# A change to a kernel

A Trainium2 kernel in raw Bass. Each change is traced through the code before it is run; then its result is given, and at the end why.

## The inputs

The reference program's inputs, by name, type and shape:

~~~text
x: float32 [4, 512, 128]
ctx_768: float32 [4, 77, 96]
mask_BxS2_bk0: bool [4, 77]
L0_xattn_ln_x_g: float32 [96]
L0_xattn_ln_x_b: float32 [96]
L0_xattn_ln_l_g: float32 [128]
L0_xattn_ln_l_b: float32 [128]
L0_xattn_qn_g: float32 [64]
L0_xattn_kn_g: float32 [64]
L0_xattn_Wq: float32 [128, 128]
L0_xattn_Wkv: float32 [256, 96]
L0_xattn_Wlkv: float32 [256, 128]
L0_xattn_Wo: float32 [128, 128]
L0_xattn_bo: float32 [128]
L0_ffn_W: float32 [8, 128, 128]
L0_ffn_b: float32 [8, 128]
L0_ffn_Wg: float32 [128, 8]
L0_ffn_bg: float32 [8]
~~~

## The kernel

This version passes the check below. Parts that the changes do not touch are left out, as marked.

~~~python
from contextlib import ExitStack
import concourse.bass as bass
from concourse import mybir
ALU = mybir.AluOpType
ACT = mybir.ActivationFunctionType
AX = mybir.AxisListType
F32 = mybir.dt.float32
F32R = mybir.dt.float32r
U32 = mybir.dt.uint32
U8 = mybir.dt.uint8
P = 128
LN_EPS = 1e-5
# ... lines 13 to 25 stand in the diff
    V.qkn 1 0   P.kT 1 0   P.qT 1 0   A.KH 1 0   A.QH 1 0   V.KL 1 0   V.QL 1 0
# ... lines 27 to 35 stand in the diff
    P.ctx_kv0 +   A.ctx_kv0 +   P.ctx_kv1 +   A.ctx_kv1 +   V.ctx_ss +   G.ctx_rk +
    P.l2T -1 0   A.l2T -1 0   G.l2L -1 0   P.qkv 1 1   A.qkv 1 1
    P.value 0 1   P.qkv 1 2   A.qkv 1 2   P.gate -1 0   V.logits -1 0   A.gexp -1 0
    P.qkv 1 3   A.qkv 1 3   A.sq 1 0   G.xbo 0 0
    V.ctx_kn +   P.ctx_kT +   A.ctx_KH +   V.ctx_KL +
    P.score 0 3   A.exp 0 3   V.top -1 0   V.ss 1 0   G.rqk 1 0
    P.low -1 0   A.low -1 0   P.value 0 2   P.gateT -1 0   V.wT -1 0   P.high -1 0   V.e23 0 0   P.bias -1 0   V.x2b -1 0
    V.high -1 0   G.sum -1 0   V.split +
    P.score 0 4   A.exp 0 4   V.qkn 1 0   V.esum1 0 0   P.low -1 1   A.low -1 1   P.high -1 1   V.high -1 1   G.sum -1 1
    P.value 0 3   P.kT 1 0   P.qT 1 0   A.KH 1 0   A.QH 1 0   V.KL 1 0   V.QL 1 0
    P.low -1 2   A.low -1 2   P.high -1 2   P.value 0 4   A.oT 0 0   V.esum2 0 0   V.high -1 2   G.sum -1 2
# ... lines 47 to 54 stand in the diff
    P.low -1 1   A.low -1 1   P.high -1 1   V.high -1 1   G.sum -1 1
    P.gateT -1 1   V.wT -1 1   P.bias -1 1   V.x2b -1 1
    P.low -1 2   A.low -1 2   P.high -1 2   V.high -1 2   G.sum -1 2
    P.low -1 3   A.low -1 3   P.high -1 3   V.high -1 3   G.sum -1 3
"""
def schedule(B, T, groups1, groups2):
    names1 = ("stats1", "rstd1", "apply1", "xT", "lnT", "lnL", "sq", "ss", "rqk", "qkn", "kT", "qT", "KH", "QH", "KL", "QL")
    names2 = ("stats2", "rstd2", "apply2", "l2T", "l2L", "gate", "logits", "gexp", "top", "gateT", "wT", "bias", "x2b")
    steps = []
    for period in range(-1, B + 1):
        text = (BEFORE if period < 0 else AFTER if period == B else PERIOD).split()
        while text:
            engine, kind = text.pop(0).split(".")
# ... lines 68 to 80 left out
def build(nc, x, ctx, mask, lxg, lxb, llg, llb, qng, kng, Wq, Wkv, Wlkv, Wo, bo, We, be, Wg, bg, out):
    B, S, C = x.shape
    _, M, CX = ctx.shape
    E = We.shape[0]
    D = qng.shape[0]
    H = C // D
    T = S // P
    KT = T + 1
    SCALE = float(D) ** -0.5
    EH = E // 2
    groups1 = [[(0, T // 2), (T // 2, T)] if i == 0 else [(0, T)] for i in range(B)]
    groups2 = [[(0, T // 2), (T // 2, T)] if i == B - 1 else [(0, T)] for i in range(B)]
    steps = schedule(B, T, groups1, groups2)
    def all1(i):
        return sum(len(g) for g in groups1[:i + 1])
    def all2(i):
        return sum(len(g) for g in groups2[:i + 1])
    def n1(i, g):
        return (all1(i - 1) if i else 0) + g + 1
    def n2(i, g):
# ... lines 101 to 109 stand in the diff
        def sb(name, shape, dt=F32):
            return st.enter_context(nc.sbuf_tensor(name, shape, dt))
        def two(name, shape, dt=F32):
            return [sb(f"{name}{n}", shape, dt) for n in range(2)]
        def sem(name):
            return st.enter_context(nc.semaphore(name))
# ... lines 116 to 118 left out
        maskf = sb("maskf", [B, M])
        rows = sb("rows", [4, P])
        crows = sb("crows", [2, CX])
# ... lines 122 to 125 left out
        Wq_sb = sb("Wq_sb", [P, C])
        Wlkv_sb = sb("Wlkv_sb", [P, 2, C])
        Wkv_sb = sb("Wkv_sb", [P, 2, CX])
        Wo_sb = sb("Wo_sb", [P, C])
        We_sb = sb("We_sb", [P, E, C])
        WeH = sb("WeH", [P, E, C], F32R)
        WeL = sb("WeL", [P, E, C], F32R)
        WqkvH = sb("WqkvH", [P, 3 * C], F32R)
        WqkvL = sb("WqkvL", [P, 3 * C], F32R)
        WctxT = sb("WctxT", [CX, 2 * C])
        WoT = sb("WoT", [P, H, C])
        Wg_sb = sb("Wg_sb", [P, P])
        bias_blk = sb("bias_blk", [P, T, C])
# ... lines 139 to 144 stand in the diff
        gain = sb("gain", [P, 1])
        gprod = sb("gprod", [P, D])
        gmax = sb("gmax", [P, 1])
        shift0 = sb("shift0", [P, 1])
        shift = sb("shift", [P, 1])
        mbias = sb("mbias", [M, B])
        cbias = sb("cbias", [M, B])
# ... lines 152 to 157 left out
        ckv = sb("ckv", [P, B, 2 * C])
# ... lines 159 to 163 left out
        cKH = sb("cKH", [P, B, M], F32R)
        cKL = sb("cKL", [P, B, M], F32R)
# ... lines 166 to 168 left out
        rstd1 = two("rstd1_", [P, T])
# ... lines 170 to 173 left out
        qkv = two("qkv", [P, T, 3 * C])
# ... lines 175 to 179 left out
        KH = two("KH", [P, S], F32R)
        KL = two("KL", [P, S], F32R)
        QH = two("QH", [P, H, S], F32R)
        QL = two("QL", [P, H, S], F32R)
        probs = [[sb(f"probs{n}_{k}", [P, H, S]) for k in range(KT)] for n in range(2)]
# ... lines 185 to 187 left out
        xbo = sb("xbo", [P, T, C])
        rden = sb("rden", [P, T, H])
        x2a = sb("x2a", [P, T, C])
        x2 = two("x2_", [P, T, C])
# ... lines 192 to 195 left out
        rstd2 = two("rstd2_", [P, T])
        l2 = sb("l2", [P, T, C])
        l2T = two("l2T", [P, S])
        l2H = two("l2H", [P, S], F32R)
        l2L = two("l2L", [P, S], F32R)
# ... lines 201 to 211 left out
        er = sb("er", [P, T, E])
        w = two("w", [P, T, E])
        wT = sb("wT", [P, P])
        scaled = two("scaled", [P, EH, C])
        pair = sb("pair", [P, EH // 2, C])
        low = sb("low", [P, C])
# ... lines 218 to 227 stand in the diff
        Wlat_in, Wo_in, Wctx_in, We_in, Wg_in, blk_in = (
            sem("Wlat_in"), sem("Wo_in"), sem("Wctx_in"), sem("We_in"), sem("Wg_in"), sem("blk_in"))
        rows_in, mask_in, gains_in, bias_in, ctx_in = (
            sem("rows_in"), sem("mask_in"), sem("gains_in"), sem("bias_in"), sem("ctx_in"))
        stored = [sem(f"stored{n}") for n in range(B)]
        ident_zeroed, ident_made, half_made, ones_made, iota_made = (
            sem("ident_zeroed"), sem("ident_made"), sem("half_made"), sem("ones_made"), sem("iota_made"))
# ... lines 235 to 241 stand in the diff
            sem("cmv_made"), sem("crstd_made"), sem("cxh_made"), sem("ctxT_done"), sem("cT_made"))
        ckv_done, ckv_made, css_made, crk_made, ckn_made, ckT_done, cKH_made, cKL_made = (
            sem("ckv_done"), sem("ckv_made"), sem("css_made"), sem("crk_made"), sem("ckn_made"), sem("ckT_done"),
            sem("cKH_made"), sem("cKL_made"))
        mv1_made, rstd1_made, xh_made, xT_done, lnT_made, lnL_made = (
            sem("mv1_made"), sem("rstd1_made"), sem("xh_made"), sem("xT_done"), sem("lnT_made"), sem("lnL_made"))
        qkv_done, qkv_made, sq_made, ss_made, rqk_made, qkn_made = (
            sem("qkv_done"), sem("qkv_made"), sem("sq_made"), sem("ss_made"), sem("rqk_made"), sem("qkn_made"))
        kT_done, KH_made, KL_made, qT_done, QH_made, QL_made = (
            sem("kT_done"), sem("KH_made"), sem("KL_made"), sem("qT_done"), sem("QH_made"), sem("QL_made"))
        scores_done, probs_made, O_done, oT_made, e01_made, esum_made = (
            sem("scores_done"), sem("probs_made"), sem("O_done"), sem("oT_made"), sem("e01_made"), sem("esum_made"))
        xbo_made, proj_done, x2_made, mv2_made, rstd2_made, l2_made, l2T_done, l2T_made, l2L_made = (
            sem("xbo_made"), sem("proj_done"), sem("x2_made"), sem("mv2_made"), sem("rstd2_made"), sem("l2_made"),
            sem("l2T_done"), sem("l2T_made"), sem("l2L_made"))
        gate_done, lg_made, lgs_made, eg_made, w_made, gateT_done, wT_made, bias_done, x2b_made = (
            sem("gate_done"), sem("lg_made"), sem("lgs_made"), sem("eg_made"), sem("w_made"), sem("gateT_done"),
            sem("wT_made"), sem("bias_done"), sem("x2b_made"))
        low_done, high_done, scaled_made, acc_made, res_made = (
# ... lines 261 to 266 stand in the diff
            "qT": lambda i, g: (QL_made, n1(i, g)),
            "ctxT": lambda i, n: (cT_made, 1),
            "ctx_kv0": lambda i, n: (ckv_made, 1),
            "ctx_kv1": lambda i, n: (ckv_made, 2),
            "ctx_kT": lambda i, n: (cKL_made, 1),
            "proj": lambda i, t: (x2_made, T * i + t + 1),
# ... lines 273 to 279 left out
        def row(v):
            return v.rearrange("(a d) -> a d", a=1)
        def walk(engine, does):
            for who, kind, i, n in steps:
                if who == engine:
                    does[kind](i, n)
        block = st.enter_context(nc.Block())
        @block.sync
        def _(sp):
            sp.dma_start(x_sb[:, 0], x[0].rearrange("(p t) c -> p t c", t=T)).then_inc(x_in[0], 16)
# ... lines 290 to 297 stand in the diff
            for i in range(1, B):
                sp.dma_start(x_sb[:, i], x[i].rearrange("(p t) c -> p t c", t=T)).then_inc(x_in[i], 16)
            for i in range(B):
                dst = out[i].rearrange("(p t) c -> p t c", t=T)
                if i < B - 1:
                    sp.wait_ge(res_made, T * (i + 1))
                    sp.dma_start(dst, res[i % 2][:]).then_inc(stored[i], 16)
                else:
                    for t in range(T):
                        sp.wait_ge(res_made, T * i + t + 1)
                        sp.dma_start(dst[:, t], res[i % 2][:, t]).then_inc(stored[i], 16)
            for i in range(B):
                sp.wait_ge(stored[i], 16 * (T if i == B - 1 else 1))
        @block.gpsimd
        def _(pool):
            count = [0]
            def step(ins):
                count[0] += 1
                ins.then_inc(pool_step, 1)
                pool.wait_ge(pool_step, count[0])
            pool.memset(ident[:], 0.0).then_inc(ident_zeroed, 1)
            pool.wait_ge(ident_zeroed, 1)
# ... lines 320 to 329 stand in the diff
                pool.wait_ge(mv1_made, n1(i, g))
                pool.wait_ge(half_made, 1)
                step(pool.tensor_scalar(var1[k][:, a:z], mv1[k][:, a:z, 1], 1.0 + LN_EPS, LN_EPS * LN_EPS,
                                        ALU.mult, ALU.add))
                pool.tensor_tensor(rstd1[k][:, a:z], var1[k][:, a:z], half[:, a:z], ALU.pow).then_inc(rstd1_made, 1)
            def lnL_(i, g):
# ... lines 336 to 339 left out
                pool.tensor_tensor(lnL[:, a:z], lnT[:, a:z], lnH[:, a:z].bitcast(F32),
                                   ALU.subtract).then_inc(lnL_made, 1)
# ... lines 342 to 350 left out
            def ctx_rstd_(i, n):
                pool.wait_ge(cmv_made, 1)
                step(pool.tensor_scalar(cvar[:], cmv[:, :, 1], 1.0, LN_EPS, ALU.mult, ALU.add))
                pool.tensor_tensor(crstd[:], cvar[:], half[0:M, 0:B], ALU.pow).then_inc(crstd_made, 1)
            def ctx_rk_(i, n):
                pool.wait_ge(css_made, 1)
# ... lines 357 to 363 stand in the diff
            def xbo_(i, n):
                pool.wait_ge(bias_in, 32)
                pool.wait_ge(x_in[i], 16)
                if i >= 1:
                    pool.wait_ge(x2_made, T * i)
                pool.tensor_tensor(xbo[:], x_sb[:, i], bo_b[:].unsqueeze(1).to_broadcast([P, T, C]),
                                   ALU.add).then_inc(xbo_made, 1)
            def rstd2_(i, g):
# ... lines 372 to 375 left out
                pool.tensor_tensor(rstd2[k][:, a:z], var2[k][:, a:z], half[:, a:z], ALU.pow).then_inc(rstd2_made, 1)
            def l2L_(i, g):
# ... lines 378 to 382 left out
                pool.tensor_tensor(l2L[k][:, a:z], l2T[k][:, a:z], l2H[k][:, a:z].bitcast(F32),
                                   ALU.subtract).then_inc(l2L_made, 1)
            def sum_(i, t):
                n = T * i + t
                pool.wait_ge(scaled_made, n + 1)
                step(pool.tensor_tensor(pair[:], scaled[n % 2][:, 0:EH // 2], scaled[n % 2][:, EH // 2:EH], ALU.add))
                step(pool.tensor_tensor(low[:], pair[:, 0], pair[:, 1], ALU.add))
                pool.wait_ge(acc_made, n + 1)
# ... lines 391 to 416 stand in the diff
            act.dma_start(Wlkv_sb[:], Wlkv.rearrange("(a o) c -> o a c", a=2)).then_inc(Wlat_in, 16)
            act.dma_start(gq_b[:], row(qng).to_broadcast([P, D])).then_inc(gains_in, 16)
            act.dma_start(gk_b[:], row(kng).to_broadcast([P, D])).then_inc(gains_in, 16)
            act.dma_start(Wo_sb[:], Wo).then_inc(Wo_in, 16)
            act.dma_start(Wkv_sb[:], Wkv.rearrange("(a o) c -> o a c", a=2)).then_inc(Wctx_in, 16)
# ... lines 422 to 439 stand in the diff
                act.wait_ge(cols_made, 1)
                if i >= 1:
                    act.wait_ge(qkv_done, T * i)
                    act.wait_ge(lnL_made, all1(i - 1))
                for dst in (lnT, lnH):
                    last = act.activation(dst[:, a:z], ring("xT", i, g)[:, a:z], ACT.Identity, bias=cols[:, 1:2],
                                          scale=cols[:, 0:1])
                last.then_inc(lnT_made, 1)
            def qkv_(i, t):
# ... lines 449 to 451 left out
                act.copy(qkv[i % 2][:, t], ring("qkv", i, t)[:, 0:3 * C]).then_inc(qkv_made, 1)
            def sq_(i, g):
                a, z = groups1[i][g]
                act.wait_ge(qkv_made, T * i + z)
                if i >= 1:
                    act.wait_ge(ss_made, all1(i - 1))
                act.activation(sq[:, a:z], qkv[i % 2][:, a:z, 0:2 * C], ACT.Square).then_inc(sq_made, 1)
            def KH_(i, g):
                a, z = (t * P for t in groups1[i][g])
# ... lines 461 to 467 stand in the diff
                a, z = (t * P for t in groups1[i][g])
# ... lines 469 to 475 stand in the diff
                last.then_inc(QH_made, 1)
            def ctxT_(i, n):
                act.wait_ge(ctxT_done, 1)
                act.activation(cT[:].rearrange("c b m -> c (b m)"), ring("ctxT", 0, 0)[0:CX, 0:B * M], ACT.Identity,
                               bias=ccols[:, 1:2], scale=ccols[:, 0:1]).then_inc(cT_made, 1)
            def ctx_kv_(n):
                act.wait_ge(ckv_done, n + 1)
                act.wait_ge(pads_zeroed, 1)
                act.copy(ckv[0:M, 2 * n:2 * n + 2].rearrange("m b c -> m (b c)"),
                         ring(f"ctx_kv{n}", 0, 0)[0:M, :]).then_inc(ckv_made, 1)
            def ctx_KH_(i, n):
                act.wait_ge(ckT_done, 1)
# ... lines 488 to 508 stand in the diff
                    act.wait_ge(proj_done, T * i)
                act.copy(oT[:], O_ps[:]).then_inc(oT_made, 1)
            def l2T_(i, g):
                a, z = (t * P for t in groups2[i][g])
                k = i % 2
# ... lines 514 to 521 left out
            def gexp_(i, g):
# ... lines 523 to 526 left out
                act.activation(eg[i % 2][:, a:z], lgs[i % 2][:, a:z], ACT.Exp).then_inc(eg_made, 1)
            def low_(i, t):
# ... lines 529 to 533 left out
                ps = ring("low", i, t)[:].rearrange("p (e c) -> p e c", e=EH)
# ... lines 535 to 537 left out
            walk("A", dict(weights=weights_, weights2=weights2_, lnT=lnT_, qkv=qkv_,
                           sq=sq_, KH=KH_, QH=QH_, ctxT=ctxT_, ctx_kv0=lambda i, n: ctx_kv_(0),
                           ctx_kv1=lambda i, n: ctx_kv_(1), ctx_KH=ctx_KH_, exp=exp_, oT=oT_, l2T=l2T_, gexp=gexp_,
                           low=low_))
        @block.vector
        def _(dve):
            count = [0]
            def step(ins):
# ... lines 546 to 558 stand in the diff
            def bounds_(i, n):
                dve.wait_ge(gains_in, 32)
                dve.wait_ge(dve_step, step(dve.tensor_tensor(gprod[:], gq_b[:], gk_b[:], ALU.mult)))
# ... lines 562 to 574 stand in the diff
                dve.tensor_copy(WeH[:], We_sb[:]).then_inc(WeH_made, 1)
                dve.wait_ge(WeH_made, 1)
                dve.tensor_tensor(WeL[:], We_sb[:], WeH[:].bitcast(F32), ALU.subtract).then_inc(WeL_made, 1)
            def stats1_(i, g):
# ... lines 579 to 583 left out
                dve.wait_ge(dve_step, step(last))
# ... lines 585 to 597 left out
            def ss_(i, g):
# ... lines 599 to 602 left out
                dve.tensor_reduce(ss[:, a:z], sq[:, a:z].rearrange("p t (g d) -> p t g d", d=D), AX.X,
                                  ALU.add).then_inc(ss_made, 1)
            def qkn_(i, g):
# ... lines 606 to 610 left out
                dve.tensor_tensor(qkn[:, a:z].rearrange("p t (g d) -> p t g d", d=D),
                                  qkv[i % 2][:, a:z, 0:2 * C].rearrange("p t (g d) -> p t g d", d=D),
                                  rqk[:, a:z].unsqueeze(3).to_broadcast([P, z - a, 2 * H, D]),
                                  ALU.mult).then_inc(qkn_made, 1)
            def KL_(i, g):
                a, z = (t * P for t in groups1[i][g])
                dve.wait_ge(KH_made, n1(i, g))
                dve.scalar_tensor_tensor(KL[i % 2][:, a:z], ring("kT", i, g)[:, a:z], gain[:, 0:1],
                                         KH[i % 2][:, a:z].bitcast(F32), ALU.mult, ALU.subtract).then_inc(KL_made, 1)
# ... lines 620 to 624 left out
                    last = dve.tensor_tensor(QL[i % 2][r, h, a:z], ring("qT", i, g)[r, a:z],
                                             QH[i % 2][r, h, a:z].bitcast(F32), ALU.subtract)
                last.then_inc(QL_made, 1)
            def ctx_stats_(i, n):
# ... lines 629 to 631 left out
                dve.wait_ge(dve_step, step(last))
# ... lines 633 to 641 left out
            def ctx_ss_(i, n):
                dve.wait_ge(ckv_made, 2)
                dve.wait_ge(dve_step, step(dve.tensor_tensor(csq[:], ckv[0:M, :, 0:C], ckv[0:M, :, 0:C], ALU.mult)))
                dve.tensor_reduce(css[:], csq[:].rearrange("m b (h d) -> m (b h) d", d=D), AX.X,
                                  ALU.add).then_inc(css_made, 1)
            def ctx_kn_(i, n):
                dve.wait_ge(crk_made, 1)
                dve.tensor_tensor(ckn[:].rearrange("m b (h d) -> m b h d", d=D),
                                  ckv[0:M, :, 0:C].rearrange("m b (h d) -> m b h d", d=D),
                                  crk[:].rearrange("m (b h) -> m b h", b=B).unsqueeze(3).to_broadcast([M, B, H, D]),
                                  ALU.mult).then_inc(ckn_made, 1)
            def ctx_KL_(i, n):
                dve.wait_ge(cKH_made, 1)
                dve.scalar_tensor_tensor(cKL[:].rearrange("c b m -> c (b m)"), ring("ctx_kT", 0, 0)[:, 0:B * M],
# ... lines 656 to 662 stand in the diff
            def esum1_(i, n):
                dve.wait_ge(dve_step, count[0])
                dve.wait_ge(e01_made, i + 1)
# ... lines 666 to 682 stand in the diff
                dve.wait_ge(x2_made, T * i + z)
                for t in range(a, z):
                    last = dve.bn_stats(stat2[k][:, t], x2[k][:, t])
                dve.wait_ge(dve_step, step(last))
# ... lines 687 to 699 left out
            def logits_(i, g):
# ... lines 701 to 706 left out
                dve.tensor_tensor(lg[k][:, a:z], ring("gate", i, g)[:].rearrange("p (t c) -> p t c", t=T)[:, a:z, 0:E],
                                  bg_b[:].unsqueeze(1).to_broadcast([P, n, E]), ALU.add).then_inc(lg_made, 1)
                dve.wait_ge(lg_made, n2(i, g))
                dve.wait_ge(dve_step, step(dve.tensor_reduce(nmx[k][:, a:z], lg[k][:, a:z], AX.X, ALU.max, negate=True)))
                dve.tensor_tensor(lgs[k][:, a:z], lg[k][:, a:z], nmx[k][:, a:z].unsqueeze(2).to_broadcast([P, n, E]),
                                  ALU.add).then_inc(lgs_made, 1)
            def top_(i, g):
# ... lines 714 to 716 left out
                dve.wait_ge(iota_made, 1)
# ... lines 718 to 721 left out
                dve.wait_ge(dve_step, maxed)
# ... lines 723 to 725 left out
                dve.wait_ge(dve_step, summed)
                inverse = step(dve.reciprocal(erc[:, a:z], esm[:, a:z]))
                dve.wait_ge(dve_step, indexed)
                numbers = step(dve.tensor_copy(topf[:, a:z], topi[:, a:z, 0:2]))
                dve.wait_ge(dve_step, inverse)
                step(dve.tensor_tensor(er[:, a:z], eg[k][:, a:z], erc[:, a:z].unsqueeze(2).to_broadcast([P, n, E]), ALU.mult))
                dve.wait_ge(dve_step, numbers)
# ... lines 733 to 735 left out
                dve.wait_ge(dve_step, count[0])
                dve.wait_ge(dve_step, step(dve.tensor_tensor(eq1[:, a:z], eq1[:, a:z], eq2[:, a:z], ALU.add)))
# ... lines 738 to 740 left out
                dve.tensor_tensor(w[k][:, a:z], er[:, a:z], eq1[:, a:z], ALU.mult).then_inc(w_made, 1)
            def wT_(i, g):
                a, z = groups2[i][g]
                dve.wait_ge(gateT_done, n2(i, g))
                dve.wait_ge(pads_zeroed, 1)
                if n2(i, g) > 1:
                    dve.wait_ge(bias_done, n2(i, g) - 1)
                dve.tensor_copy(wT[0:z * E], ring("gateT", i, g)[0:z * E, 0:P]).then_inc(wT_made, 1)
            def x2b_(i, g):
                a, z = groups2[i][g]
                dve.wait_ge(bias_done, n2(i, g))
                dve.tensor_tensor(x2b[i % 2][:, a:z], ring("bias", i, g)[:].rearrange("p (t c) -> p t c", c=C)[:, a:z],
                                  x2[i % 2][:, a:z], ALU.add).then_inc(x2b_made, 1)
            def high_(i, t):
# ... lines 755 to 760 left out
                ps = ring("high", i, t)[:].rearrange("p (e c) -> p e c", e=EH)
                src = x2b[i % 2][:, t]
                for e in range(EH - 1):
                    dve.wait_ge(dve_step, step(dve.scalar_tensor_tensor(
                        part[e][:], ps[:, e], w[i % 2][:, t, EH + e:EH + e + 1], src, ALU.mult, ALU.add)))
# ... lines 766 to 772 stand in the diff
                           high=high_))
        @block.tensor
        def _(pe):
            def free(kind, i, n):
                if (kind, i, n) in before:
                    was, wi, wn = before[(kind, i, n)]
                    pe.wait_ge(*RELEASED[was](wi, wn))
            def three(dst, lH, lL, rH, rL):
                pe.matmul(dst, lH, rH, start=True, stop=False)
                pe.matmul(dst, lH, rL, start=False, stop=False)
                return pe.matmul(dst, lL, rH, start=False, stop=True)
# ... lines 784 to 805 stand in the diff
                pe.wait_ge(xh_made, n1(i, g))
                for t in range(*groups1[i][g]):
                    last = pe.transpose(ring("xT", i, g)[:, t * P:(t + 1) * P], xh[:, t], ident[:])
                last.then_inc(xT_done, 1)
            def qkv_(i, t):
# ... lines 811 to 813 left out
                if i == 0:
                    pe.wait_ge(WqkvL_made, 1)
                c = slice(t * P, (t + 1) * P)
                three(ring("qkv", i, t)[:, 0:3 * C], lnH[:, c], lnL[:, c], WqkvH[:], WqkvL[:]).then_inc(qkv_done, 1)
# ... lines 818 to 835 left out
            def ctx_kv_(n):
                free(f"ctx_kv{n}", 0, 0)
                pe.wait_ge(cT_made, 1)
                pe.wait_ge(WctxT_made, 1)
# ... lines 840 to 843 left out
            def ctx_kT_(i, n):
                free("ctx_kT", 0, 0)
                pe.wait_ge(ckn_made, 1)
                for b in range(B):
# ... lines 848 to 873 stand in the diff
                                     stop=(n == KT - 1))
                if n == KT - 1:
                    last.then_inc(O_done, 1)
# ... lines 877 to 882 stand in the diff
                pe.wait_ge(esum_made, i + 1)
                pe.wait_ge(ones_made, 1)
                for h in range(H):
                    last = pe.matmul(ps[:, (H + h) * C:(H + h + 1) * C], esum[i % 2][:, h, c], ones[:],
                                     start=True, stop=True)
                last.then_inc(proj_done, 1)
# ... lines 889 to 894 left out
            def gate_(i, g):
                free("gate", i, g)
                pe.wait_ge(l2T_made, n2(i, g))
                pe.wait_ge(Wg_in, 16)
# ... lines 899 to 902 left out
            def gateT_(i, g):
# ... lines 904 to 906 left out
                pe.transpose(ring("gateT", i, g)[0:z * E, 0:P], w[i % 2][:, 0:z].rearrange("p t e -> p (t e)"),
                             ident[:]).then_inc(gateT_done, 1)
# ... lines 909 to 922 left out
            walk("P", dict(weights=weights_, params=params_, weights2=weights2_, xT=xT_, qkv=qkv_, kT=kT_, qT=qT_,
                           ctxT=ctxT_, ctx_kv0=lambda i, n: ctx_kv_(0), ctx_kv1=lambda i, n: ctx_kv_(1),
                           ctx_kT=ctx_kT_, score=score_, value=value_, proj=proj_, l2T=l2T_, gate=gate_,
                           gateT=gateT_, bias=bias_, low=lambda i, t: experts("low", i, t, 0, low_done),
                           high=lambda i, t: experts("high", i, t, EH, high_done)))
# ... lines 928 to 949 left out
~~~

## The check

Each version is built for the chip and then run in the instruction-level simulator with its race detector on. The run must end, and the outputs must be finite and agree with the reference within bounds. A version can fail by a data race, a semaphore race, a deadlock, NaN or inf, wrong values, a read of memory that it has not written, or a refusal by the build. The simulator fills memory that was never written with NaN and refuses most reads of bytes that still belong to an earlier tile.

## Change 1, to the kernel above

~~~diff
--- before.py
+++ after.py
@@ -13,13 +13,13 @@
 RMS_EPS = 1e-8
 MASKED = 1e30
 SAFE_EXP = 60.0
-RING = 3
+RING = 7
 BEFORE = """
     P.weights 1 0   V.mask 1 0
-    V.stats1 1 0   V.stats1 1 1   G.rstd1 1 0   G.rstd1 1 1   V.apply1 1 0   V.apply1 1 1   G.weights 1 0
+    V.stats1 1 0   V.stats1 1 1   G.rstd1 1 0   G.rstd1 1 1   V.apply1 1 0   V.apply1 1 1
     P.params 1 0   V.params 1 0   A.weights 1 0   V.weights 1 0
     P.xT 1 0   A.lnT 1 0   G.lnL 1 0   P.xT 1 1   A.lnT 1 1   G.lnL 1 1
-    V.bounds 1 0
+    V.bounds 1 0   V.zeros 1 0   G.biases 1 0
     P.qkv 1 0   A.qkv 1 0   P.qkv 1 1   A.qkv 1 1   A.sq 1 0   V.ss 1 0   G.rqk 1 0
     P.qkv 1 2   A.qkv 1 2   P.qkv 1 3   A.qkv 1 3   A.sq 1 1   V.ss 1 1   G.rqk 1 1
     P.weights2 1 0   A.weights2 1 0
@@ -27,9 +27,9 @@
     V.qkn 1 1   P.kT 1 1   P.qT 1 1   A.KH 1 1   A.QH 1 1   V.KL 1 1   V.QL 1 1
 """
 PERIOD = """
-    P.score 0 0   A.exp 0 0   V.stats1 1 0   G.rstd1 1 0   P.proj -1 0   V.x2 -1 0   P.proj -1 1   V.x2 -1 1
+    P.score 0 0   A.exp 0 0   V.stats1 1 0   G.rstd1 1 0   P.proj -1 0      P.proj -1 1   V.x2 -1 0
     V.apply1 1 0
-    P.score 0 1   A.exp 0 1   P.proj -1 2   V.x2 -1 2   P.proj -1 3   V.x2 -1 3   V.stats2 -1 0   G.rstd2 -1 0
+    P.score 0 1   A.exp 0 1   P.proj -1 2      P.proj -1 3   V.x2 -1 1   V.stats2 -1 0   G.rstd2 -1 0
     P.xT 1 0   A.lnT 1 0   G.lnL 1 0
     V.ctx_stats +   G.ctx_rstd +   V.ctx_apply +   P.ctxT +   A.ctxT +
     P.value 0 0   V.apply2 -1 0   G.e01 0 0   P.qkv 1 0   A.qkv 1 0   P.score 0 2   A.exp 0 2
@@ -47,8 +47,8 @@
     P.low -1 3   A.low -1 3   P.high -1 3   V.high -1 3   G.sum -1 3
 """
 AFTER = """
-    P.proj -1 0   V.x2 -1 0   P.proj -1 1   V.x2 -1 1   V.stats2 -1 0   G.rstd2 -1 0
-    P.proj -1 2   V.x2 -1 2   P.proj -1 3   V.x2 -1 3   V.stats2 -1 1   G.rstd2 -1 1
+    P.proj -1 0      P.proj -1 1   V.x2 -1 0   V.stats2 -1 0   G.rstd2 -1 0
+    P.proj -1 2      P.proj -1 3   V.x2 -1 1   V.stats2 -1 1   G.rstd2 -1 1
     V.apply2 -1 0   P.l2T -1 0   A.l2T -1 0   G.l2L -1 0   V.apply2 -1 1   P.l2T -1 1   A.l2T -1 1   G.l2L -1 1
     P.gate -1 0   V.logits -1 0   A.gexp -1 0   V.top -1 0   P.low -1 0   P.gate -1 1   V.logits -1 1   A.gexp -1 1   V.top -1 1
     P.gateT -1 0   V.wT -1 0   A.low -1 0   P.high -1 0   P.bias -1 0   V.x2b -1 0   V.high -1 0   G.sum -1 0
@@ -101,9 +101,10 @@
         return (all2(i - 1) if i else 0) + g + 1
     def group2_of(i, t):
         return next(g for g, (a, z) in enumerate(groups2[i]) if a <= t < z)
-    RING_JOBS = ("xT", "qkv", "kT", "qT", "ctxT", "ctx_kv0", "ctx_kv1", "ctx_kT", "proj", "l2T", "gate", "gateT",
-                 "bias", "low", "high")
-    jobs = [(kind, i, n) for engine, kind, i, n in steps if engine == "P" and kind in RING_JOBS]
+    jobs = []
+    for engine, kind, i, n in steps:
+        if engine == "P" and kind != "value":
+            jobs += [(kind, i, H * n + h) for h in range(H)] if kind == "score" else [(kind, i, n)]
     slot = {job: n % RING for n, job in enumerate(jobs)}
     before = {job: jobs[n - RING] for n, job in enumerate(jobs) if n >= RING}
     with ExitStack() as st:
@@ -139,6 +140,7 @@
         ident = sb("ident", [P, P])
         ones = sb("ones", [P, P])
         half = sb("half", [P, 4 * T])
+        warm = sb("warm", [P, 1])
         iota_e = sb("iota_e", [P, E])
         cols = sb("cols", [P, 4])
         ccols = sb("ccols", [CX, 2])
@@ -218,10 +220,8 @@
         acc = two("acc", [P, C])
         part = [sb(f"part{n}", [P, C]) for n in range(EH - 1)]
         res = two("res", [P, T, C])
-        S_ps = [st.enter_context(nc.psum_tensor(f"S_ps{n}", [P, H, S], F32)) for n in range(2)]
         O_ps = st.enter_context(nc.psum_tensor("O_ps", [P, S], F32))
         R_ps = [st.enter_context(nc.psum_tensor(f"R_ps{n}", [P, S], F32)) for n in range(RING)]
-        Wqkv_ps, cols_ps, Wo_ps, Wctx_ps = S_ps[1][:, 0], S_ps[1][:, 1], O_ps, S_ps[0][:, 1]
         def ring(kind, i, n):
             return R_ps[slot[(kind, i, n)]]
         x_in = [sem(f"x_in{n}") for n in range(B)]
@@ -235,7 +235,7 @@
         Wg_zeroed, blk_zeroed, Q_zeroed, pads_zeroed = sem("Wg_zeroed"), sem("blk_zeroed"), sem("Q_zeroed"), sem("pads_zeroed")
         mask_made, cols_done, cols_made, gain_made, shift_made, cbias_made = (
             sem("mask_made"), sem("cols_done"), sem("cols_made"), sem("gain_made"), sem("shift_made"), sem("cbias_made"))
-        Wlat_done, Wo_done, Wctx_done = sem("Wlat_done"), sem("Wo_done"), sem("Wctx_done")
+        Wlat_done, Wctx_done = sem("Wlat_done"), sem("Wctx_done")
         WqkvH_made, WqkvL_made, WoT_made, WctxT_made = sem("WqkvH_made"), sem("WqkvL_made"), sem("WoT_made"), sem("WctxT_made")
         WeH_made, WeL_made = sem("WeH_made"), sem("WeL_made")
         cmv_made, crstd_made, cxh_made, ctxT_done, cT_made = (
@@ -261,6 +261,10 @@
             sem("low_done"), sem("high_done"), sem("scaled_made"), sem("acc_made"), sem("res_made"))
         dve_step, pool_step = sem("dve_step"), sem("pool_step")
         RELEASED = {
+            "weights": lambda i, n: (WqkvL_made, 1),
+            "params": lambda i, n: (cbias_made, 1),
+            "weights2": lambda i, n: (WctxT_made, 1),
+            "score": lambda i, n: (probs_made, H * KT * i + n + 1),
             "xT": lambda i, g: (lnT_made, n1(i, g)),
             "qkv": lambda i, t: (qkv_made, T * i + t + 1),
             "kT": lambda i, g: (KL_made, n1(i, g)),
@@ -290,8 +294,8 @@
             for n, v in enumerate((llg, llb)):
                 sp.dma_start(rows[n:n + 1, :], row(v)).then_inc(rows_in, 16)
             for n, v in enumerate((qng, kng)):
-                for h in range(H):
-                    sp.dma_start(rows[2 + n:3 + n, h * D:(h + 1) * D], row(v)).then_inc(rows_in, 16)
+                sp.dma_start(rows[2 + n:3 + n, :].rearrange("a (h d) -> a h d", h=H),
+                             row(v).unsqueeze(1).to_broadcast([1, H, D])).then_inc(rows_in, 16)
             sp.dma_start(mask8[:], mask).then_inc(mask_in, 16)
             for n, v in enumerate((lxg, lxb)):
                 sp.dma_start(crows[n:n + 1, :], row(v)).then_inc(rows_in, 16)
@@ -320,10 +324,13 @@
             pool.affine_select(out=ident[:], in_=ident[:], compare_op=ALU.not_equal, fill=1.0, base=0,
                                pattern=[[-1, P]], channel_multiplier=1).then_inc(ident_made, 1)
             pool.memset(half[:], -0.5).then_inc(half_made, 1)
-            for n in range(2):
-                pool.memset(QH[n][:].bitcast(F32), 0.0)
-                last = pool.memset(QL[n][:].bitcast(F32), 0.0)
-            last.then_inc(Q_zeroed, 1)
+            pool.memset(Wg_sb[:], 0.0).then_inc(Wg_zeroed, 1)
+            pool.memset(bias_blk[:], 0.0).then_inc(blk_zeroed, 1)
+            pool.dma_start(We_sb[:], We.rearrange("e h o -> h e o")).then_inc(We_in, 16)
+            pool.wait_ge(Wg_zeroed, 1)
+            pool.dma_start(Wg_sb[:, 0:E], Wg).then_inc(Wg_in, 16)
+            pool.iota(iota_e[:], pattern=[[1, E]], base=0, channel_multiplier=0,
+                      allow_small_or_imprecise_dtypes=True).then_inc(iota_made, 1)
             def rstd1_(i, g):
                 a, z = groups1[i][g]
                 k = i % 2
@@ -357,7 +364,7 @@
                 step(pool.tensor_scalar(cms[:], css[:], 1.0 / D, RMS_EPS * RMS_EPS, ALU.mult, ALU.max))
                 pool.tensor_tensor(crk[:], cms[:], half[0:M, 0:B * H], ALU.pow).then_inc(crk_made, 1)
             def e01_(i, n):
-                pool.wait_ge(probs_made, KT * i + 2)
+                pool.wait_ge(probs_made, H * (KT * i + 2))
                 if i >= 1:
                     pool.wait_ge(esum_made, i)
                 pool.tensor_tensor(e01[:], probs[i % 2][0][:], probs[i % 2][1][:], ALU.add).then_inc(e01_made, 1)
@@ -391,26 +398,12 @@
                 if t == 0 and i >= 2:
                     pool.wait_ge(stored[i - 2], 16)
                 pool.tensor_tensor(res[i % 2][:, t], low[:], acc[n % 2][:], ALU.add).then_inc(res_made, 1)
-            def weights_(i, n):
-                pool.memset(ckv[:], 0.0)
-                pool.memset(wT[:], 0.0)
-                pool.memset(WoT[:], 0.0)
-                for k in range(2):
-                    last = pool.memset(probs[k][T][:], 0.0)
-                last.then_inc(pads_zeroed, 1)
-                pool.memset(ones[:], 1.0).then_inc(ones_made, 1)
-                pool.memset(Wg_sb[:], 0.0).then_inc(Wg_zeroed, 1)
-                pool.memset(bias_blk[:], 0.0).then_inc(blk_zeroed, 1)
-                pool.iota(iota_e[:], pattern=[[1, E]], base=0, channel_multiplier=0,
-                          allow_small_or_imprecise_dtypes=True).then_inc(iota_made, 1)
-                pool.dma_start(We_sb[:], We.rearrange("e h o -> h e o")).then_inc(We_in, 16)
-                pool.wait_ge(Wg_zeroed, 1)
-                pool.dma_start(Wg_sb[:, 0:E], Wg).then_inc(Wg_in, 16)
+            def biases_(i, n):
                 pool.wait_ge(blk_zeroed, 1)
                 for t in range(T):
                     pool.dma_start(bias_blk[E * t:E * (t + 1), t], be).then_inc(blk_in, 16)
             walk("G", dict(rstd1=rstd1_, lnL=lnL_, rqk=rqk_, ctx_rstd=ctx_rstd_, ctx_rk=ctx_rk_, e01=e01_, xbo=xbo_,
-                           rstd2=rstd2_, l2L=l2L_, sum=sum_, weights=weights_))
+                           rstd2=rstd2_, l2L=l2L_, sum=sum_, biases=biases_))
         @block.scalar
         def _(act):
             act.dma_start(Wq_sb[:], Wq).then_inc(Wlat_in, 16)
@@ -422,18 +415,19 @@
             act.dma_start(ctx_sb[:], ctx.rearrange("b m c -> m b c")).then_inc(ctx_in, 16)
             act.dma_start(bo_b[:], row(bo).to_broadcast([P, C])).then_inc(bias_in, 16)
             act.dma_start(bg_b[:], row(bg).to_broadcast([P, E])).then_inc(bias_in, 16)
+            act.wait_ge(half_made, 1)
+            act.activation(warm[:], half[:, 0:1], ACT.Exp)
             def weights_(i, n):
                 act.wait_ge(Wlat_done, 1)
-                act.copy(WqkvH[:], Wqkv_ps[:, 0:3 * C]).then_inc(WqkvH_made, 1)
+                act.copy(WqkvH[:], ring("weights", 0, 0)[:, 0:3 * C]).then_inc(WqkvH_made, 1)
             def weights2_(i, n):
-                act.wait_ge(Wo_done, 1)
+                act.wait_ge(Wctx_done, 1)
                 act.wait_ge(pads_zeroed, 1)
                 for h in range(H):
                     r = slice(h * D, (h + 1) * D)
-                    last = act.copy(WoT[r, h], Wo_ps[r, 0:C])
+                    last = act.copy(WoT[r, h], ring("weights2", 0, 0)[r, 0:C])
                 last.then_inc(WoT_made, 1)
-                act.wait_ge(Wctx_done, 1)
-                act.copy(WctxT[:], Wctx_ps[0:CX, 0:2 * C]).then_inc(WctxT_made, 1)
+                act.copy(WctxT[:], ring("weights2", 0, 0)[0:CX, C:3 * C]).then_inc(WctxT_made, 1)
             def lnT_(i, g):
                 a, z = (t * P for t in groups1[i][g])
                 act.wait_ge(xT_done, n1(i, g))
@@ -461,7 +455,7 @@
                 act.wait_ge(kT_done, n1(i, g))
                 act.wait_ge(gain_made, 1)
                 if i >= 2:
-                    act.wait_ge(scores_done, KT * (i - 1))
+                    act.wait_ge(scores_done, H * KT * (i - 1))
                 act.activation(KH[i % 2][:, a:z], ring("kT", i, g)[:, a:z], ACT.Identity,
                                scale=gain[:, 0:1]).then_inc(KH_made, 1)
             def QH_(i, g):
@@ -469,7 +463,7 @@
                 act.wait_ge(qT_done, n1(i, g))
                 act.wait_ge(Q_zeroed, 1)
                 if i >= 2:
-                    act.wait_ge(scores_done, KT * (i - 1))
+                    act.wait_ge(scores_done, H * KT * (i - 1))
                 for h in range(H):
                     r = slice(h * D, (h + 1) * D)
                     last = act.copy(QH[i % 2][r, h, a:z], ring("qT", i, g)[r, a:z])
@@ -488,21 +482,21 @@
                 act.activation(cKH[:].rearrange("c b m -> c (b m)"), ring("ctx_kT", 0, 0)[:, 0:B * M], ACT.Identity,
                                scale=gain[:, 0:1]).then_inc(cKH_made, 1)
             def exp_(i, n):
-                g = KT * i + n
-                act.wait_ge(scores_done, g + 1)
-                if g == 0:
-                    act.wait_ge(shift_made, 1)
+                act.wait_ge(shift_made, 1)
                 if i >= 2 and n == 0:
                     act.wait_ge(O_done, i - 1)
                     act.wait_ge(esum_made, i - 1)
-                if n < T:
-                    act.activation(probs[i % 2][n][:], S_ps[g % 2][:], ACT.Exp, bias=shift[:, 0:1]).then_inc(probs_made, 1)
-                else:
-                    if i == 0:
-                        act.wait_ge(cbias_made, 1)
-                        act.wait_ge(pads_zeroed, 1)
-                    act.activation(probs[i % 2][n][0:M], S_ps[g % 2][0:M], ACT.Exp,
-                                   bias=cbias[:, i:i + 1]).then_inc(probs_made, 1)
+                if n == T and i == 0:
+                    act.wait_ge(cbias_made, 1)
+                    act.wait_ge(pads_zeroed, 1)
+                for h in range(H):
+                    act.wait_ge(scores_done, H * (KT * i + n) + h + 1)
+                    ps = ring("score", i, H * n + h)
+                    if n < T:
+                        last = act.activation(probs[i % 2][n][:, h], ps[:], ACT.Exp, bias=shift[:, 0:1])
+                    else:
+                        last = act.activation(probs[i % 2][n][0:M, h], ps[0:M], ACT.Exp, bias=cbias[:, i:i + 1])
+                    last.then_inc(probs_made, 1)
             def oT_(i, n):
                 act.wait_ge(O_done, i + 1)
                 if i >= 1:
@@ -546,13 +540,26 @@
                 count[0] += 1
                 ins.then_inc(dve_step, 1)
                 return count[0]
+            for n in range(2):
+                dve.memset(QH[n][:].bitcast(F32), 0.0)
+                last = dve.memset(QL[n][:].bitcast(F32), 0.0)
+            last.then_inc(Q_zeroed, 1)
+            def zeros_(i, n):
+                dve.memset(WoT[:], 0.0)
+                dve.memset(ckv[:], 0.0)
+                dve.memset(wT[:], 0.0)
+                for k in range(2):
+                    last = dve.memset(probs[k][T][:], 0.0)
+                last.then_inc(pads_zeroed, 1)
+                dve.memset(ones[:], 1.0).then_inc(ones_made, 1)
             def mask_(i, n):
                 dve.wait_ge(mask_in, 16)
                 dve.tensor_copy(maskf[:], mask8[:]).then_inc(mask_made, 1)
             def params_(i, n):
                 dve.wait_ge(cols_done, 1)
-                dve.tensor_copy(cols[:], cols_ps[:, 0:4])
-                dve.tensor_copy(ccols[:], cols_ps[0:CX, 4:6]).then_inc(cols_made, 1)
+                ps = ring("params", 0, 0)
+                dve.tensor_copy(cols[:], ps[:, 0:4])
+                dve.tensor_copy(ccols[:], ps[0:CX, 4:6]).then_inc(cols_made, 1)
                 dve.wait_ge(cols_made, 1)
                 dve.scalar_tensor_tensor(gain[:], cols[:, 2:3], SCALE, cols[:, 3:4], ALU.mult,
                                          ALU.mult).then_inc(gain_made, 1)
@@ -562,13 +569,13 @@
                 dve.wait_ge(dve_step, step(dve.tensor_reduce(gmax[:], gprod[:], AX.X, ALU.max, apply_absolute_value=True)))
                 dve.wait_ge(dve_step, step(dve.tensor_scalar(shift0[:], gmax[:], -D * SCALE, SAFE_EXP, ALU.mult, ALU.add)))
                 dve.tensor_scalar(shift[:], shift0[:], 0.0, None, ALU.min).then_inc(shift_made, 1)
-                dve.wait_ge(dve_step, step(dve.tensor_scalar(mbias[:], cols_ps[0:M, 8:8 + B], 1.0, MASKED,
-                                                             ALU.subtract, ALU.mult)))
+                dve.wait_ge(dve_step, step(dve.tensor_scalar(mbias[:], ring("params", 0, 0)[0:M, 8:8 + B],
+                                                             1.0, MASKED, ALU.subtract, ALU.mult)))
                 dve.wait_ge(shift_made, 1)
                 dve.tensor_scalar(cbias[:], mbias[:], shift[0:M, 0:1], None, ALU.add).then_inc(cbias_made, 1)
             def weights_(i, n):
                 dve.wait_ge(WqkvH_made, 1)
-                dve.tensor_tensor(WqkvL[:], Wqkv_ps[:, 0:3 * C], WqkvH[:].bitcast(F32),
+                dve.tensor_tensor(WqkvL[:], ring("weights", 0, 0)[:, 0:3 * C], WqkvH[:].bitcast(F32),
                                   ALU.subtract).then_inc(WqkvL_made, 1)
             def split_(i, n):
                 dve.wait_ge(We_in, 16)
@@ -656,7 +663,7 @@
                                          gain[:, 0:1], cKH[:].rearrange("c b m -> c (b m)").bitcast(F32),
                                          ALU.mult, ALU.subtract).then_inc(cKL_made, 1)
             def e23_(i, n):
-                dve.wait_ge(probs_made, KT * i + 4)
+                dve.wait_ge(probs_made, H * (KT * i + 4))
                 if i >= 2:
                     dve.wait_ge(proj_done, T * (i - 1))
                 step(dve.tensor_tensor(esum[i % 2][:], probs[i % 2][2][:], probs[i % 2][3][:], ALU.add))
@@ -666,17 +673,25 @@
                 step(dve.tensor_tensor(esum[i % 2][:], esum[i % 2][:], e01[:], ALU.add))
             def esum2_(i, n):
                 dve.wait_ge(dve_step, count[0])
-                dve.wait_ge(probs_made, KT * (i + 1))
+                dve.wait_ge(probs_made, H * KT * (i + 1))
                 dve.tensor_tensor(esum[i % 2][0:M], esum[i % 2][0:M], probs[i % 2][T][0:M], ALU.add).then_inc(esum_made, 1)
-            def x2_(i, t):
-                dve.wait_ge(proj_done, T * i + t + 1)
+            def x2_(i, k):
+                tiles = (2 * k, 2 * k + 1)
                 dve.wait_ge(xbo_made, i + 1)
-                ps = ring("proj", i, t)[:].rearrange("p (g c) -> p g c", c=C)
-                dve.wait_ge(dve_step, step(dve.reciprocal(rden[:, t], ps[:, H:2 * H, 0])))
-                dve.wait_ge(dve_step, step(dve.scalar_tensor_tensor(
-                    x2a[:, t], ps[:, 0], rden[:, t, 0:1], xbo[:, t], ALU.mult, ALU.add)))
-                dve.scalar_tensor_tensor(x2[i % 2][:, t], ps[:, 1], rden[:, t, 1:2], x2a[:, t],
-                                         ALU.mult, ALU.add).then_inc(x2_made, 1)
+                for t in tiles:
+                    dve.wait_ge(proj_done, T * i + t + 1)
+                    ps = ring("proj", i, t)[:].rearrange("p (g c) -> p g c", c=C)
+                    divided = step(dve.reciprocal(rden[:, t], ps[:, H:2 * H, 0]))
+                dve.wait_ge(dve_step, divided)
+                for t in tiles:
+                    ps = ring("proj", i, t)[:].rearrange("p (g c) -> p g c", c=C)
+                    added = step(dve.scalar_tensor_tensor(x2a[:, t], ps[:, 0], rden[:, t, 0:1], xbo[:, t],
+                                                          ALU.mult, ALU.add))
+                dve.wait_ge(dve_step, added)
+                for t in tiles:
+                    ps = ring("proj", i, t)[:].rearrange("p (g c) -> p g c", c=C)
+                    dve.scalar_tensor_tensor(x2[i % 2][:, t], ps[:, 1], rden[:, t, 1:2], x2a[:, t],
+                                             ALU.mult, ALU.add).then_inc(x2_made, 1)
             def stats2_(i, g):
                 a, z = groups2[i][g]
                 k = i % 2
@@ -766,7 +781,7 @@
                     src = part[e][:]
                 dve.scalar_tensor_tensor(acc[n % 2][:], ps[:, EH - 1], w[i % 2][:, t, E - 1:E], src,
                                          ALU.mult, ALU.add).then_inc(acc_made, 1)
-            walk("V", dict(mask=mask_, params=params_, bounds=bounds_, weights=weights_, split=split_, stats1=stats1_,
+            walk("V", dict(zeros=zeros_, mask=mask_, params=params_, bounds=bounds_, weights=weights_, split=split_, stats1=stats1_,
                            apply1=apply1_, ss=ss_, qkn=qkn_, KL=KL_, QL=QL_, ctx_stats=ctx_stats_, ctx_apply=ctx_apply_,
                            ctx_ss=ctx_ss_, ctx_kn=ctx_kn_, ctx_KL=ctx_KL_, e23=e23_, esum1=esum1_, esum2=esum2_,
                            x2=x2_, stats2=stats2_, apply2=apply2_, logits=logits_, top=top_, wT=wT_, x2b=x2b_,
@@ -784,22 +799,26 @@
             def weights_(i, n):
                 pe.wait_ge(ident_made, 1)
                 pe.wait_ge(Wlat_in, 32)
-                pe.transpose(Wqkv_ps[:, 0:C], Wq_sb[:], ident[:])
+                ps = ring("weights", 0, 0)
+                pe.transpose(ps[:, 0:C], Wq_sb[:], ident[:])
                 for a in range(2):
-                    last = pe.transpose(Wqkv_ps[:, (a + 1) * C:(a + 2) * C], Wlkv_sb[:, a], ident[:])
+                    last = pe.transpose(ps[:, (a + 1) * C:(a + 2) * C], Wlkv_sb[:, a], ident[:])
                 last.then_inc(Wlat_done, 1)
             def params_(i, n):
-                pe.wait_ge(rows_in, 16 * 8)
+                pe.wait_ge(rows_in, 16 * 6)
                 pe.wait_ge(mask_made, 1)
-                pe.transpose(cols_ps[:, 0:4], rows[:], ident[0:4, 0:4])
-                pe.transpose(cols_ps[0:CX, 4:6], crows[:], ident[0:2, 0:2])
-                pe.transpose(cols_ps[0:M, 8:8 + B], maskf[:], ident[0:B, 0:B]).then_inc(cols_done, 1)
+                ps = ring("params", 0, 0)
+                pe.transpose(ps[:, 0:4], rows[:], ident[0:4, 0:4])
+                pe.transpose(ps[0:CX, 4:6], crows[:], ident[0:2, 0:2])
+                pe.transpose(ps[0:M, 8:8 + B], maskf[:], ident[0:B, 0:B]).then_inc(cols_done, 1)
             def weights2_(i, n):
+                free("weights2", 0, 0)
+                ps = ring("weights2", 0, 0)
                 pe.wait_ge(Wo_in, 16)
-                pe.transpose(Wo_ps[:, 0:C], Wo_sb[:], ident[:]).then_inc(Wo_done, 1)
                 pe.wait_ge(Wctx_in, 16)
+                pe.transpose(ps[:, 0:C], Wo_sb[:], ident[:])
                 for a in range(2):
-                    last = pe.transpose(Wctx_ps[0:CX, a * C:(a + 1) * C], Wkv_sb[:, a], ident[:])
+                    last = pe.transpose(ps[0:CX, (a + 1) * C:(a + 2) * C], Wkv_sb[:, a], ident[:])
                 last.then_inc(Wctx_done, 1)
             def xT_(i, g):
                 free("xT", i, g)
@@ -848,26 +867,24 @@
                     last = pe.transpose(ring("ctx_kT", 0, 0)[:, b * M:(b + 1) * M], ckn[:, b], ident[0:M, 0:M])
                 last.then_inc(ckT_done, 1)
             def score_(i, n):
-                k = KT * i + n
-                if k >= 2:
-                    pe.wait_ge(probs_made, k - 1)
-                else:
-                    pe.wait_ge(*((WctxT_made, 1) if k == 0 else (cbias_made, 1)))
                 pe.wait_ge(KL_made, all1(i))
                 pe.wait_ge(QL_made, all1(i))
+                c = slice(n * P, (n + 1) * P)
+                if n == T:
+                    pe.wait_ge(cKL_made, 1)
                 for h in range(H):
+                    free("score", i, H * n + h)
+                    ps = ring("score", i, H * n + h)
                     if n < T:
-                        c = slice(n * P, (n + 1) * P)
-                        last = three(S_ps[k % 2][:, h], KH[i % 2][:, c], KL[i % 2][:, c], QH[i % 2][:, h], QL[i % 2][:, h])
+                        last = three(ps[:], KH[i % 2][:, c], KL[i % 2][:, c], QH[i % 2][:, h], QL[i % 2][:, h])
                     else:
-                        pe.wait_ge(cKL_made, 1)
-                        last = three(S_ps[k % 2][0:M, h], cKH[:, i], cKL[:, i], QH[i % 2][:, h], QL[i % 2][:, h])
-                last.then_inc(scores_done, 1)
+                        last = three(ps[0:M], cKH[:, i], cKL[:, i], QH[i % 2][:, h], QL[i % 2][:, h])
+                    last.then_inc(scores_done, 1)
             def value_(i, n):
-                pe.wait_ge(probs_made, KT * i + n + 1)
-                if n == 0:
-                    pe.wait_ge(*((oT_made, i) if i else (WoT_made, 1)))
+                if i >= 1 and n == 0:
+                    pe.wait_ge(oT_made, i)
                 for h in range(H):
+                    pe.wait_ge(probs_made, H * (KT * i + n) + h + 1)
                     lo = 2 * C + h * D if n < T else C + h * D
                     v = qkv[i % 2][:, n, lo:lo + D] if n < T else ckv[:, i, lo:lo + D]
                     last = pe.matmul(O_ps[h * D:(h + 1) * D, :], v, probs[i % 2][n][:, h], start=(n == 0),
@@ -877,6 +894,7 @@
             def proj_(i, t):
                 free("proj", i, t)
                 pe.wait_ge(oT_made, i + 1)
+                pe.wait_ge(WoT_made, 1)
                 ps = ring("proj", i, t)
                 c = slice(t * P, (t + 1) * P)
                 pe.matmul(ps[:, 0:H * C], oT[:, c], WoT[:].rearrange("p h c -> p (h c)"), start=True, stop=True)
~~~

### Trace

1. The diff, hunk by hunk.
 - RING goes 3 to 7. G.weights goes; V.zeros and G.biases enter BEFORE.
 - PERIOD and AFTER pair V.x2: one call per two proj tiles.
 - The job list takes every P kind but value; score gives H entries.
 - `warm` [P,1] is added. S_ps and its aliases go; R_ps has 7 banks. Wo_done goes. RELEASED gains weights, params, weights2, score.
 - The qng/kng row loads become one broadcast DMA each.
 - Pool start: the Q memsets leave; Wg_sb, bias_blk, We, Wg and iota move up. e01 counts by H.
 - ACT: warm Exp, ring reads in weights/weights2, scores_done times H, per-head exp.
 - DVE: Q memsets, zeros_, ring reads in params/bounds/weights, e23 and esum2 times H, the new x2_.
 - PE: weights, params (rows_in 96), weights2, score, value and proj waits.

2. PSUM space. The proj view has 2H blocks of C in S columns, and its V reads use blocks 0, 1 and H:2H. So H=2, C=128, S=512, T=4, KT=5. Each R_ps is 512 fp32 = 2 KiB, one bank. 7 + O_ps = 8 banks, exactly full. Before: 4 + 1 + 3 = 8. SBUF grows by one small column.

3. First ring trips. Jobs: weights 0, params 1, xT 2 and 3, qkv 4,5,6,7, weights2 8, kT 9, qT 10, kT 11, qT 12, then score (0,0) at 13. PE `weights_` and `params_` call no free; can that race? Their indices 0 and 1 are below 7, so nothing precedes them. qkv 3 takes slot 0 and waits `WqkvL_made` 1; V raises it after waiting `WqkvH_made`, so both readers are done. weights2 takes slot 1 through its new free and waits `cbias_made` 1. The mbias read of params is waited through dve_step before that, so the late reader is covered. The old direct waits on WctxT_made and cbias_made in score are thereby replaced.

4. weights2 layout: Wo in columns 0:128, Wkv halves in 128:384. ACT copies `[r, 0:C]` and `[0:CX, C:3 * C]`, which match. Release is WctxT_made, after the WoT copies on strict-FIFO ACT. Transposes accumulate nothing, so clearing bits in the bank costs nothing.

5. Score. Period 0 entries are n' = H*n+h = 0..9. Exp raises probs_made to H*KT*i+n'+1: 1, 2, ... 10; the RELEASED formula agrees. Middle, i=1, n=2, h=1: scores_done wait is 2*(5+2)+1+1 = 16, the 16th increment. Last of i=3: 40. KH/QH at i=2 wait scores_done 10, all of period 0. e01 waits 4, e23 waits 8, esum2 waits 10 at i=0. Value h waits its own head. All agree with in-order increments.

6. Each head's three matmuls begin with start=True in their own bank. The Trainium skill's page "PSUM — Partial Sum Buffer" states that first_mm clears the whole bank in the written quadrants. Could that break another open group? The ring lets a bank hold one job only. For O_ps the two heads write partitions 0:64 and 64:128, different quadrants, so n=0 of head 1 leaves head 0's bits alone.

7. Could ring order deadlock? PERIOD's PE jobs are s0 x2, proj 0,1, s1 x2, proj 2,3, xT, qkv0, s2 x2, l2T, qkv1, qkv2, gate, qkv3, s3 x2, low0, gateT, high0, bias, s4 x2, low1, high1, kT, qT, low2, high2, low3, high3, with ctx jobs once. A job could hang if the consumer of the job seven back stood later in the list. The longest gaps: proj 0 is consumed after proj 1; high0 after bias, one job on; kT after qT. All are far under seven. In AFTER, low0 is consumed after gate 1 and gateT. In BEFORE, params is consumed by V.bounds before the qkv steps. No cycle.

8. Paired x2. Tiles (0,1) then (2,3). `divided` and `added` are the last dve_step of each pair, covering both reciprocals and both adds. The third loop reads x2a after that and increments x2_made per tile: 4i+1..4i+4. proj release 4i+t+1 fits. AFTER's stats2 group 0 needs 4i+2, ready after x2 0. PERIOD's stats2 for a whole group needs 4i+4 and follows x2 1. xbo's rewrite waits 4i, so it follows all reads.

9. Moved zeroing. QH memsets are now on DVE; ACT waits Q_zeroed, incremented on the last QL memset, and earlier ones on the FIFO engine precede it. The detector's accepted pattern is the cols copy before `cols_made`. V's QL reads QH output, so it follows QH_made and Q_zeroed. pads_zeroed: weights2, ctx_kv and exp at n=T wait on ACT, wT on V. Value reads all 128 partitions of probs[T]; its probs_made wait passes through ACT's pads_zeroed wait. For probs[1][T] the same increment covers both memsets.

10. Value at i=0 loses WoT_made. Was that guarding more than WoT? It guarded O_ps, formerly Wo_ps; O_ps now has no other user. WoT itself is guarded in proj. ones_made is still waited there.

11. rows_in: llg, llb, qng, kng, lxg, lxb = 6 DMAs = 96. The broadcast destination [1,2,64] names each of 128 columns once; the repeat is on the source, which the Trainium skill's page "DMA: Bandwidth & Descriptors" allows.

12. Pool: We_sb has no earlier writer; the Wg DMA waits Wg_zeroed; the be DMAs in biases wait blk_zeroed. iota_made is still waited in top. Warm Exp waits half_made and reads the -0.5 values; warm is never read. V.zeros depends only on mask, params, weights and bounds before it, none of which needs pads_zeroed, so A.weights2 gets its count.

13. Left-out bodies (kT, qT, ctxT, l2T, experts, bias) hold their own free calls and cannot be checked; the printed lines show no stale count. The riskiest new access is weights2 overwriting the params bank that bounds reads late, closed by `"params": lambda i, n: (cbias_made, 1)`. No fault stands; the version is expected to pass.

Verdict before the run: it passes the check (chance of passing: 88 in 100).

### Result

The version passed the check.

## Why change 1 passed

A near version failed with a data race:

~~~text
PsumBankConflict: PSUM bank conflict (core 0): Activation READ(R_ps1) and the earlier PE WRITE(R_ps1) both use PSUM bank 2, partitions 0-31, and nothing orders them: the earlier instruction is PE instruction #25 and engine Activation is only synchronized with PE instructions through #23.
Prior Instruction I-1532 :  PE Matmult out=[dt.float32@R_ps1_set+256:[[512, 96], [1, 128]]] in=[dt.float32@ident_set:[[128, 128], [1, 128]], dt.float32@Wkv_sb_set+96:[[192, 128], [1, 96]]] start_tensor_calc=True stop_tensor_calc=True is_transpose=True tile_size=(128, 128) tile_position=(0, 0)  update:S[Wctx_done]++1
[cut]
~~~

From that version to this one:

~~~diff
--- before.py
+++ after.py
@@ -236,5 +236,5 @@
         mask_made, cols_done, cols_made, gain_made, shift_made, cbias_made = (
             sem("mask_made"), sem("cols_done"), sem("cols_made"), sem("gain_made"), sem("shift_made"), sem("cbias_made"))
-        Wlat_done, Wo_done, Wctx_done = sem("Wlat_done"), sem("Wo_done"), sem("Wctx_done")
+        Wlat_done, Wctx_done = sem("Wlat_done"), sem("Wctx_done")
         WqkvH_made, WqkvL_made, WoT_made, WctxT_made = sem("WqkvH_made"), sem("WqkvL_made"), sem("WoT_made"), sem("WctxT_made")
         WeH_made, WeL_made = sem("WeH_made"), sem("WeL_made")
@@ -422,5 +422,5 @@
                 act.copy(WqkvH[:], ring("weights", 0, 0)[:, 0:3 * C]).then_inc(WqkvH_made, 1)
             def weights2_(i, n):
-                act.wait_ge(Wo_done, 1)
+                act.wait_ge(Wctx_done, 1)
                 act.wait_ge(pads_zeroed, 1)
                 for h in range(H):
@@ -428,5 +428,4 @@
                     last = act.copy(WoT[r, h], ring("weights2", 0, 0)[r, 0:C])
                 last.then_inc(WoT_made, 1)
-                act.wait_ge(Wctx_done, 1)
                 act.copy(WctxT[:], ring("weights2", 0, 0)[0:CX, C:3 * C]).then_inc(WctxT_made, 1)
             def lnT_(i, g):
@@ -817,6 +816,6 @@
                 ps = ring("weights2", 0, 0)
                 pe.wait_ge(Wo_in, 16)
-                pe.transpose(ps[:, 0:C], Wo_sb[:], ident[:]).then_inc(Wo_done, 1)
                 pe.wait_ge(Wctx_in, 16)
+                pe.transpose(ps[:, 0:C], Wo_sb[:], ident[:])
                 for a in range(2):
                     last = pe.transpose(ps[0:CX, (a + 1) * C:(a + 2) * C], Wkv_sb[:, a], ident[:])
~~~

The easiest break was `weights2`. Before the change, its transposes went to two banks: Wo to `O_ps`, and Wkv to `S_ps[0][:, 1]`. A read of the first could therefore overlap writes to the second. Now all three go to `ring("weights2", 0, 0)`, job 8, so slot 8 mod 7 = 1, `R_ps1`.

`act.wait_ge(Wctx_done, 1)` before the WoT copies keeps it right. The increment sits on the last Wkv transpose, and PE matmuls complete in program order (skill page), so all three writes are finished.

The near version had `act.wait_ge(Wo_done, 1)` there, with the increment on the Wo transpose and the Wkv transposes following. Its message names an Activation read of `R_ps1` against the PE write at `R_ps1_set+256`, the second Wkv half, which updates `Wctx_done`. Activation was synchronized through PE #23, likely the Wo transpose; the write is #25. The read is likely a WoT copy from columns 0:128, while the write is in columns 256:384.

Disjoint columns do not help. The message and the PSUM page both state the rule by bank and partitions: PE and Activation may not touch one bank × quadrant at the same time.

On a chip. No chip run of this version is shown, and a pass in the simulator leaves that open.

The trace in hindsight. The forecast was right. No single step decided it; step 4 came nearest to the real risk but checked only columns, the release and the bits. It never tested whether ACT reads while PE still writes the shared bank, which `Wctx_done` closes. Step 13 names the late `params` read as riskiest; that hazard is closed as stated, but it is not the one the near version met.

Step 12 is false: "depends only on mask, params, weights and bounds before it". Two `V.stats1` and two `V.apply1` also precede `V.zeros`. The printed `rstd1_` waits only `mv1_made`, `half_made` and, through `step`, Pool's own `pool_step`, so the conclusion survives there.

Step 9 leans on an "accepted pattern" of the detector. Step 13 guesses that left-out bodies "hold their own free calls". The pass settles both for the simulator only.

To carry over. When results that had separate PSUM banks are packed into one bank, check that every reader on another engine waits for the last write to that bank × quadrant, not only for the write of its own columns, or that the later writes wait for that reader.
